# A change to a kernel

A Trainium2 kernel in raw Bass. Each change is traced through the code before it is run; then its result is given, and at the end why.

## The inputs

From the reference program:

~~~python
kernel_name = 'mk_conv_seq_d1_conv_nchw256_136b67'
_drawn_inputs = setup_inputs
def setup_inputs(seed: int = 0):
    np.random.seed(seed)
    _w = jnp.asarray
    def _rec_inputs():
        import jax
        import jax.numpy as jnp
        _gk = jax.random.key(seed)
        x = -0.0002928 + 1 * jax.random.normal(jax.random.fold_in(_gk, 1), (4, 256, 64, 64), jnp.float32)
        return x
    x = _rec_inputs()
    def _L0_conv_setup():
        import jax, jax.numpy as jnp
        import numpy as np
        B, C, H, W = (4, 256, 64, 64)
        CK = C // 8
        key = jax.random.key(seed)
        ks = jax.random.split(key, 9)
        s = 0.02
        return {'x': jax.random.normal(ks[0], (B, C, H, W), dtype=jnp.float32), 'Wq': jax.random.normal(ks[1], (CK, C), dtype=jnp.float32) * s, 'bq': jnp.zeros((CK,), dtype=jnp.float32), 'Wk': jax.random.normal(ks[2], (CK, C), dtype=jnp.float32) * s, 'bk': jnp.zeros((CK,), dtype=jnp.float32), 'Wv': jax.random.normal(ks[3], (C, C), dtype=jnp.float32) * s, 'bv': jnp.zeros((C,), dtype=jnp.float32), 'gamma': jnp.asarray(0.01, dtype=jnp.float32), 'Wf': jax.random.normal(ks[4], (C, 2 * C), dtype=jnp.float32) * s, 'bf': jnp.zeros((C,), dtype=jnp.float32)}
    _L0_conv_all = _L0_conv_setup()
    _L0_conv_in = {k: v for k, v in _L0_conv_all.items() if k in ('Wq', 'bq', 'Wk', 'bk', 'Wv', 'bv', 'gamma', 'Wf', 'bf', )}
    del _L0_conv_all
    return {
        "x": x,
        "L0_conv_Wq": _L0_conv_in["Wq"],
        "L0_conv_bq": _L0_conv_in["bq"],
        "L0_conv_Wk": _L0_conv_in["Wk"],
        "L0_conv_bk": _L0_conv_in["bk"],
        "L0_conv_Wv": _L0_conv_in["Wv"],
        "L0_conv_bv": _L0_conv_in["bv"],
        "L0_conv_gamma": _L0_conv_in["gamma"],
        "L0_conv_Wf": _L0_conv_in["Wf"],
        "L0_conv_bf": _L0_conv_in["bf"],
    }
def setup_inputs(seed=0):
    import zlib
    import numpy as np
    out = dict(_drawn_inputs(seed))
    spreads = {'L0_conv_bq': (0.0, 2.0),
     'L0_conv_bk': (0.0, 2.0),
     'L0_conv_bv': (0.0, 2.0),
     'L0_conv_bf': (0.0, 0.1)}
    factors = {'L0_conv_Wq': 25.934, 'L0_conv_Wk': 25.584, 'L0_conv_Wv': 25.517}
    for name, (base, spread) in spreads.items():
        noise = np.random.default_rng([zlib.crc32(name.encode()), seed]).standard_normal(out[name].shape)
        drawn = base * np.exp(spread * noise) if base else spread * noise
        out[name] = jnp.asarray(drawn.astype(out[name].dtype))
    for name, factor in factors.items():
        out[name] = (out[name] * factor).astype(out[name].dtype)
    return out
~~~

## The kernel

This version passes the check below.

~~~python
import concourse.bass as bass
from concourse import mybir
from contextlib import ExitStack
F32 = mybir.dt.float32
F32R = mybir.dt.float32r
ALU = mybir.AluOpType
ACT = mybir.ActivationFunctionType
AX_X = mybir.AxisListType.X
P = 128
W = 512
def attention_conv(nc, x, wkqT, wv, wf1T, wf2T, vectors, out):
    IMAGES, C_IN, N = x.shape
    CK = wkqT.shape[1] // 2
    VECTORS = vectors.shape[1]
    KT = C_IN // P
    CHUNKS = N // W
    JT = N // P
    JC = W // P
    I = 256
    BLOCKS = N // I
    IT = I // P
    JQ = 4
    QUADS = JT // JQ
    STEPS = BLOCKS * QUADS
    SLOTS = 12
    AHEAD = 12
    HALVES = 2 * STEPS
    BANKS = 3
    CV = C_IN + 2
    OUTS = 3
    R3 = 3 * CK
    SCALE = float(CK) ** -0.5
    assert C_IN == KT * P == 2 * P and R3 == 96 and CHUNKS == 8 and BLOCKS == 16 and QUADS == 8 and OUTS == 3
    BETWEEN = {2: 8, 3: 9, 4: 10, 5: 11}
    MADE = {q: k for k, q in enumerate((0, 1, 8, 2, 9, 3, 10, 4, 11, 5, 6, 7))}
    LAST_CONV = 2 * len(MADE) % BANKS + 2
    USES = [len(range(r, BLOCKS, OUTS)) for r in range(OUTS)]
    x_v = x.rearrange("b (k p) n -> b p k n", p=P)
    out_v = out.rearrange("b (k p) n -> b p k n", p=P)
    conv_d = nc.dram_tensor("conv_d", (IMAGES, C_IN, N), F32, kind="Internal").ap()
    conv_v = conv_d.rearrange("b (k p) n -> b p k n", p=P)
    with ExitStack() as ctx:
        def sb(name, shape, dt):
            return ctx.enter_context(nc.sbuf_tensor(name, shape, dt))
        def sem(name):
            return ctx.enter_context(nc.semaphore(name))
        keys = sb("keys", [R3, N], F32R)
        queries = sb("queries", [R3, N], F32R)
        val_hi = sb("val_hi", [P, JT, CV], F32R)
        val_lo = sb("val_lo", [P, JT, C_IN], F32R)
        raw = sb("raw", [P, SLOTS, JQ, I], F32)
        hi = sb("hi", [P, 2, JQ * I], F32R)
        lo = sb("lo", [P, 2, JQ * I], F32R)
        xf = sb("xf", [P, 2, KT, W], F32)
        conv_st = sb("conv_st", [P, KT, W], F32)
        result = sb("result", [P, OUTS, KT, I], F32)
        o_norm = sb("o_norm", [P, IT, C_IN], F32)
        top = sb("top", [P, 2, 2, I], F32)
        top_m = sb("top_m", [P, OUTS, I], F32)
        top_j = sb("top_j", [P, I], F32)
        top_col = sb("top_col", [P, IT], F32)
        inv = sb("inv", [P, IT], F32)
        ident = sb("ident", [P, P], F32)
        wvf_hi = sb("wvf_hi", [P, KT, C_IN], F32R)
        wvf_lo = sb("wvf_lo", [P, KT, C_IN], F32R)
        wf2_hi = sb("wf2_hi", [P, KT, C_IN], F32R)
        wf2_lo = sb("wf2_lo", [P, KT, C_IN], F32R)
        wkq_hi = sb("wkq_hi", [P, KT, 4, CK], F32R)
        wkq_lo = sb("wkq_lo", [P, KT, 4, CK], F32R)
        bkkqq = sb("bkkqq", [P, 1], F32)
        vec = sb("vec", [P, VECTORS], F32)
        bias = sb("bias", [P, KT], F32)
        bv_c, bf_c, gam = vec[:, 0:KT], vec[:, KT:2 * KT], vec[:, 2 * KT:2 * KT + 1]
        bkq = vec[:, 2 * KT + 1:2 * KT + 2]
        wv_raw = raw[:, 8, 0:2]
        wf1_raw = raw[:, 8, 2:4]
        wf2_raw = raw[:, 9, 0:2]
        wkq_raw = raw[:, 9, 2, 0:KT * 2 * CK].rearrange("p (k n) -> p k n", k=KT)
        wkq_twice = raw[:, 9, 2, 0:KT * 2 * CK].rearrange("p (u c) -> p u c", c=CK).unsqueeze(2).broadcast_to(
            (P, KT * 2, 2, CK))
        ps_s = ctx.enter_context(nc.psum_tensor("ps_s", [P, BANKS, 2, I], F32))
        ps_p = ctx.enter_context(nc.psum_tensor("ps_p", [P, 2, W], F32))
        ps_t = ctx.enter_context(nc.psum_tensor("ps_t", [P, W], F32))
        ps_o = ctx.enter_context(nc.psum_tensor("ps_o", [P, 2, W], F32))
        wkq_loaded, wvf_loaded, wf2_loaded = sem("wkq_loaded"), sem("wvf_loaded"), sem("wf2_loaded")
        vec_loaded = sem("vec_loaded")
        wkq_hi_done, wf2_hi_done, wvf_hi_done = sem("wkq_hi_done"), sem("wf2_hi_done"), sem("wvf_hi_done")
        wkq_split, wf2_split, wvf_split = sem("wkq_split"), sem("wf2_split"), sem("wvf_split")
        wvf_ready, id_zeroed, id_made, ones_done = sem("wvf_ready"), sem("id_zeroed"), sem("id_made"), sem("ones_done")
        x_loaded = [sem(f"x_loaded{i}") for i in range(2)]
        x_hi_done, x_split = sem("x_hi_done"), sem("x_split")
        kq_ready, bkq_spread = sem("kq_ready"), sem("bkq_spread")
        k_hi_done, q_hi_done, k_out, q_out = sem("k_hi_done"), sem("q_hi_done"), sem("k_out"), sem("q_out")
        conv_ready, conv_done = sem("conv_ready"), sem("conv_done")
        conv_stored = [sem(f"conv_stored{i}") for i in range(2)]
        v_ready, v_hi_done, v_free = sem("v_ready"), sem("v_hi_done"), sem("v_free")
        s_ready, raw_done, max_done = sem("s_ready"), sem("raw_done"), sem("max_done")
        top_j_done, top_t_ready, top_col_done = sem("top_j_done"), sem("top_t_ready"), sem("top_col_done")
        m_ready = sem("m_ready")
        m_done, sub0_done = sem("m_done"), sem("sub0_done")
        sub_done, hi_done, p_done, lo_done, pv_done = (
            sem("sub_done"), sem("hi_done"), sem("p_done"), sem("lo_done"), sem("pv_done"))
        o_half_ready = sem("o_half_ready")
        inv_done, o_scaled, o_turned, finished = sem("inv_done"), sem("o_scaled"), sem("o_turned"), sem("finished")
        conv_loaded = [sem(f"conv_loaded{i}") for i in range(OUTS)]
        stored = [sem(f"stored{i}") for i in range(OUTS)]
        def span(c):
            return slice(c * W, (c + 1) * W)
        def snap(eng, value):
            return value if isinstance(value, int) else eng.snap(value)
        def images(eng, project, attend, finish_last):
            def project_image(b, first):
                for c in range(CHUNKS):
                    project(b, c, first)
            def attend_image(b, last_image):
                attend(b, 0, 0, last_image)
                with eng.Fori(0, 4) as t:
                    for k in range(1, 4):
                        attend(b, t * 3 + k, k % 3, last_image)
                for n in range(13, BLOCKS):
                    attend(b, n, n % 3, last_image)
            project_image(0, True)
            with eng.Fori(0, IMAGES - 1) as b:
                attend_image(b, False)
                project_image(b + 1, False)
            attend_image(IMAGES - 1, True)
            finish_last(IMAGES)
        block = ctx.enter_context(nc.Block())
        @block.sync
        def _(sp):
            def load_x(b, c):
                sp.dma_start(xf[:, c % 2], x_v[bass.ds(b, 1), :, :, span(c)].rearrange(
                    "b p k n -> p (b k) n")).then_inc(x_loaded[c % 2], 16)
            def store_conv(b, c):
                for ot in range(KT):
                    sp.wait_ge(conv_done, b * (2 * CHUNKS) + (2 * c + ot + 1))
                    sp.dma_start(conv_v[bass.ds(b, 1), :, ot, span(c)].rearrange("b p n -> p (b n)"),
                                 conv_st[:, ot]).then_inc(conv_stored[ot], 16)
            def load_conv(b, n):
                sp.wait_ge(stored[n % OUTS], b * (16 * USES[n % OUTS]) + 16 * (n // OUTS + 1))
                sp.dma_start(result[:, n % OUTS], conv_v[bass.ds(b, 1), :, :, n * I:(n + 1) * I].rearrange(
                    "b p k n -> p (b k) n")).then_inc(conv_loaded[n % OUTS], 16)
            def store(b, n):
                sp.wait_ge(finished, b * BLOCKS + (n + 1))
                sp.dma_start(out_v[bass.ds(b, 1), :, :, n * I:(n + 1) * I].rearrange("b p k n -> p (b k) n"),
                             result[:, n % OUTS]).then_inc(stored[n % OUTS], 16)
            def project_image(b):
                for c in range(CHUNKS):
                    if c + 2 < CHUNKS:
                        sp.wait_ge(x_split, b * CHUNKS + (c + 1))
                        load_x(b, c + 2)
                    store_conv(b, c)
            def attend_image(b, last_image):
                if not last_image:
                    for c in range(2):
                        sp.wait_ge(x_split, b * CHUNKS + (CHUNKS - 1 + c))
                        load_x(b + 1, c)
                for i in range(2):
                    sp.wait_ge(conv_stored[i], b * (16 * CHUNKS) + 16 * CHUNKS)
                for n in range(OUTS):
                    load_conv(b, n)
                for n in range(BLOCKS):
                    store(b, n)
                    if n + OUTS < BLOCKS:
                        load_conv(b, n + OUTS)
            for i in range(OUTS):
                sp.sem_inc(stored[i], 16)
            load_x(0, 0)
            sp.dma_start(vec[:], vectors).then_inc(vec_loaded, 16)
            sp.dma_start(wf2_raw, wf2T.rearrange("(k p) n -> p k n", p=P)).then_inc(wf2_loaded, 16)
            sp.dma_start(wv_raw, wv.rearrange("(k p) n -> p k n", p=P)).then_inc(wvf_loaded, 16)
            sp.dma_start(wf1_raw, wf1T.rearrange("(k p) n -> p k n", p=P)).then_inc(wvf_loaded, 16)
            load_x(0, 1)
            project_image(0)
            with sp.Fori(0, IMAGES - 1) as b:
                attend_image(b, False)
                project_image(b + 1)
            attend_image(IMAGES - 1, True)
            for i in range(OUTS):
                sp.wait_ge(stored[i], IMAGES * (16 * USES[i]) + 16)
        @block.tensor
        def _(pe):
            def fold_weights():
                pe.wait_ge(wvf_loaded, 32)
                pe.wait_ge(vec_loaded, 16)
                for ct in range(KT):
                    for k in range(KT):
                        nc.tensor.matmul(ps_o[:, ct, 0:C_IN], wv_raw[:, k, ct * P:(ct + 1) * P], wf1_raw[:, k, :],
                                         start=(k == 0), stop=(k == KT - 1))
                for ot in range(KT):
                    for k in range(KT):
                        last = nc.tensor.matmul(ps_s[:, 0, ot, 0:1], wf1_raw[:, k, ot * P:(ot + 1) * P], bv_c[:, k:k + 1],
                                                start=(k == 0), stop=(k == KT - 1))
                last.then_inc(wvf_ready, 1)
            def warm_up():
                pe.wait_ge(id_made, 1)
                for _ in range(12):
                    nc.tensor.matmul(ps_t[:, 0:P], ident[:], ident[:], start=True, stop=True)
            def product3(dst, a_hi, a_lo, b_hi, b_lo, halfway=None):
                terms = [(a, b, k) for k in range(KT) for a, b in ((a_hi, b_hi), (a_hi, b_lo), (a_lo, b_hi))]
                for i, (a, b, k) in enumerate(terms):
                    if i == len(terms) // 2 and halfway:
                        halfway()
                    last = nc.tensor.matmul(dst, a(k), b(k), start=(i == 0), stop=(i == len(terms) - 1))
                return last
            def x_hi(c):
                return hi[:, c % 2].rearrange("p (k n) -> p k n", k=KT)
            def x_lo(c):
                return lo[:, c % 2].rearrange("p (k n) -> p k n", k=KT)
            def scores(base, made, bank, jq, n):
                for half in range(2):
                    h = 2 * made + half
                    if not isinstance(h, int) or h >= BANKS:
                        pe.wait_ge(max_done, base + (h - 2))
                    for jl in range(2):
                        j = jq * JQ + 2 * half + jl
                        last = nc.tensor.matmul(ps_s[:, (bank + half) % BANKS, jl], keys[:, j * P:(j + 1) * P],
                                                queries[:, bass.ds(n * I, I)], start=True, stop=True)
                    last.then_inc(s_ready, 1)
            def turn_top(B, done):
                if done is not None:
                    pe.wait_ge(finished, done)
                pe.wait_ge(top_j_done, B + 1)
                for i in range(IT):
                    last = nc.tensor.transpose(ps_t[:, i * P:(i + 1) * P], top_j[:, i * P:(i + 1) * P], ident[:])
                last.then_inc(top_t_ready, 1)
            def spread_top(B):
                pe.wait_ge(top_col_done, B + 1)
                for i in range(IT):
                    last = nc.tensor.transpose(ps_t[:, I + i * P:I + (i + 1) * P], top_col[:, i:i + 1].broadcast_to((P, P)), ident[:])
                last.then_inc(m_ready, 1)
            def turn_out(B):
                pe.wait_ge(o_scaled, B * IT)
                for i in range(IT):
                    for k in range(KT):
                        last = nc.tensor.transpose(ps_t[:, k * I + i * P:k * I + (i + 1) * P],
                                                   o_norm[:, i, k * P:(k + 1) * P], ident[:])
                last.then_inc(o_turned, 1)
            def project(b, c, first):
                C = snap(pe, b * CHUNKS + c)
                start = first and c == 0
                finishing = not first and c == 0
                last_chunk = c == CHUNKS - 1
                def project_kq(c, C):
                    pe.wait_ge(x_split, C + 1)
                    product3(ps_p[:, 0], lambda k: wkq_hi[:, k], lambda k: wkq_lo[:, k],
                             lambda k: x_hi(c)[:, k, :], lambda k: x_lo(c)[:, k, :]).then_inc(kq_ready, 1)
                def convolve(dst, ot, halfway=None):
                    product3(dst, lambda k: wf2_hi[:, k, ot * P:(ot + 1) * P],
                             lambda k: wf2_lo[:, k, ot * P:(ot + 1) * P],
                             lambda k: x_hi(c)[:, k, :], lambda k: x_lo(c)[:, k, :], halfway).then_inc(conv_ready, 1)
                def project_values(j):
                    if j % 2 == 0:
                        pe.wait_ge(v_free, C * 2 + (j // 2 + 1))
                    last = product3(ps_o[:, j // 2, (j % 2) * C_IN:(j % 2 + 1) * C_IN],
                                    lambda k: x_hi(c)[:, k, j * P:(j + 1) * P], lambda k: x_lo(c)[:, k, j * P:(j + 1) * P],
                                    lambda k: wvf_hi[:, k], lambda k: wvf_lo[:, k])
                    if j % 2:
                        last.then_inc(v_ready, 1)
                def early_scores(q):
                    scores(b * HALVES, MADE[q], 2 * MADE[q] % BANKS, q % QUADS, q // QUADS)
                if last_chunk:
                    pe.wait_ge(k_out, C + 1)
                    early_scores(c)
                    for j in range(JC):
                        project_values(j)
                    turn_top(b * BLOCKS, None)
                    pe.wait_ge(q_out, C + 1)
                    convolve(ps_p[:, 0], 0, lambda: spread_top(b * BLOCKS))
                    convolve(ps_s[:, LAST_CONV].rearrange("p j i -> p (j i)"), 1)
                    return
                if start:
                    warm_up()
                    pe.wait_ge(wkq_split, 1)
                elif finishing:
                    pe.wait_ge(lo_done, b * STEPS)
                else:
                    pe.wait_ge(k_out, C)
                project_kq(c, C)
                if start:
                    fold_weights()
                    pe.wait_ge(wf2_split, 1)
                    convolve(ps_t[:], 0)
                    pe.wait_ge(wvf_split, 1)
                    pe.wait_ge(ones_done, 1)
                if finishing:
                    turn_out(b * BLOCKS)
                project_values(0)
                project_values(1)
                if not start:
                    if finishing:
                        pe.wait_ge(finished, b * BLOCKS)
                    else:
                        pe.wait_ge(conv_done, C * 2)
                    convolve(ps_t[:], 0)
                project_values(2)
                project_values(3)
                pe.wait_ge(k_out, C + 1)
                pe.wait_ge(q_out, C + 1)
                if c in BETWEEN:
                    early_scores(BETWEEN[c])
                if c == CHUNKS - 2:
                    early_scores(c)
                    project_kq(c + 1, C + 1)
                    convolve(ps_p[:, 1], 1)
                else:
                    convolve(ps_p[:, 1], 1)
                    early_scores(c)
            def attend(b, n, r, last_image):
                B = snap(pe, b * BLOCKS + n)
                Q = snap(pe, B * QUADS)
                H = snap(pe, Q * 2)
                first, last_block = isinstance(n, int) and n == 0, isinstance(n, int) and n == BLOCKS - 1
                def scores_ahead(t):
                    if isinstance(n, int) and n * QUADS + t + AHEAD >= STEPS:
                        return
                    a = t + AHEAD
                    if first and t == 1:
                        pe.wait_ge(conv_done, b * (2 * CHUNKS) + 2 * CHUNKS)
                    for half in range(2):
                        pe.wait_ge(max_done, H + (2 * a + half - 2))
                        for jl in range(2):
                            j = a % QUADS * JQ + 2 * half + jl
                            last = nc.tensor.matmul(ps_s[:, (2 * (QUADS * r + a) + half) % BANKS, jl],
                                                    keys[:, j * P:(j + 1) * P],
                                                    queries[:, bass.ds((n + a // QUADS) * I, I)], start=True, stop=True)
                        last.then_inc(s_ready, 1)
                def values(t, i, v, p, width, opens, closes):
                    for jl in range(JQ):
                        j = t * JQ + jl
                        last = nc.tensor.matmul(ps_o[:, i, 0:width], p[:, t % 2, jl * I + i * P:jl * I + (i + 1) * P],
                                                v[:, j, 0:width], start=opens and jl == 0, stop=closes and jl == JQ - 1,
                                                skip_group_check=True)
                    return last
                def lead(t, i):
                    if t == 0:
                        if first:
                            pe.wait_ge(v_free, b * (2 * CHUNKS) + (2 * CHUNKS + 1 + i))
                        else:
                            pe.wait_ge(o_scaled, B * IT + (i + 1 - IT))
                    values(t, i, val_hi, hi, CV, t == 0, False)
                    values(t, i, val_lo, hi, C_IN, False, False)
                def trail(t, i):
                    last = values(t, i, val_hi, lo, CV, False, t == QUADS - 1)
                    if i == IT - 1:
                        last.then_inc(pv_done, 1)
                    elif t == QUADS - 1:
                        last.then_inc(o_half_ready, 1)
                for t in range(QUADS):
                    pe.wait_ge(hi_done, Q + (t + 1))
                    lead(t, 0)
                    if t == 0 and not first:
                        scores_ahead(t)
                        pe.wait_ge(lo_done, Q + (t + 1))
                        trail(t, 0)
                        lead(t, 1)
                        trail(t, 1)
                    elif t == QUADS - 1:
                        pe.wait_ge(lo_done, Q + (t + 1))
                        trail(t, 0)
                        scores_ahead(t)
                        lead(t, 1)
                        trail(t, 1)
                    else:
                        lead(t, 1)
                        if t == 1 and not first:
                            pe.wait_ge(m_done, B + 1)
                            turn_out(B)
                        if t == 5 and not last_block:
                            spread_top(B + 1)
                        scores_ahead(t)
                        pe.wait_ge(lo_done, Q + (t + 1))
                        trail(t, 0)
                        trail(t, 1)
                        if t == 4 and not last_block:
                            turn_top(B + 1, None if first else B)
            def finish_last(b):
                turn_out(b * BLOCKS)
            images(pe, project, attend, finish_last)
        @block.scalar
        def _(act):
            act.dma_start(wkq_raw, wkqT.rearrange("(k p) n -> p k n", p=P)).then_inc(wkq_loaded, 16)
            act.wait_ge(id_made, 1)
            nc.scalar.activation(inv[:, 0:1], ident[:, 0:1], ACT.Exp)
            act.wait_ge(wkq_loaded, 16)
            nc.scalar.activation(wkq_hi[:].rearrange("p k (u r) c -> p (k u) r c", r=2), wkq_twice, ACT.Copy).then_inc(wkq_hi_done, 1)
            def split_x(b, c):
                act.wait_ge(x_loaded[c % 2], b * (8 * CHUNKS) + 16 * (c // 2 + 1))
                nc.scalar.activation(hi[:, c % 2], xf[:, c % 2].rearrange("p k n -> p (k n)"),
                                     ACT.Copy).then_inc(x_hi_done, 1)
            def keep_scores(base, made, bank, slot):
                for half in range(2):
                    act.wait_ge(s_ready, base + (2 * made + half + 1))
                    nc.scalar.activation(raw[:, slot, 2 * half:2 * half + 2], ps_s[:, (bank + half) % BANKS],
                                         ACT.Copy).then_inc(raw_done, 1)
            def keep_top(B, r):
                act.wait_ge(m_ready, B + 1)
                nc.scalar.activation(top_m[:, r], ps_t[:, I:2 * I], ACT.Copy).then_inc(m_done, 1)
            def project(b, c, first):
                C = snap(act, b * CHUNKS + c)
                start = first and c == 0
                finishing = not first and c == 0
                last_chunk = c == CHUNKS - 1
                def kq_hi(c, C):
                    act.wait_ge(kq_ready, C + 1)
                    nc.scalar.activation(keys[0:2 * CK, span(c)], ps_p[0:2 * CK, 0], ACT.Identity,
                                         bias=bkkqq[0:2 * CK]).then_inc(k_hi_done, 1)
                    for to in (0, 2 * CK):
                        last = nc.scalar.activation(queries[to:to + CK, span(c)], ps_p[2 * CK:R3, 0], ACT.Identity,
                                                    bias=bkkqq[2 * CK:R3])
                    last.then_inc(q_hi_done, 1)
                def conv_out(src, ot, C=C):
                    act.wait_ge(conv_ready, C * 2 + (ot + 1))
                    if not start:
                        act.wait_ge(conv_stored[ot], C * 16)
                    nc.scalar.activation(conv_st[:, ot], src, ACT.Identity, bias=bias[:, ot:ot + 1]).then_inc(conv_done, 1)
                def values_out(h):
                    act.wait_ge(v_ready, C * 2 + (h + 1))
                    nc.scalar.activation(val_hi[:, c * JC + 2 * h:c * JC + 2 * h + 2, 0:C_IN],
                                         ps_o[:, h].rearrange("p (j c) -> p j c", j=2), ACT.Copy).then_inc(v_hi_done, 1)
                def early_scores(q):
                    keep_scores(b * HALVES, MADE[q], 2 * MADE[q] % BANKS, q)
                if last_chunk:
                    early_scores(c)
                    conv_out(ps_p[:, 1], 1, C - 1)
                    values_out(0)
                    values_out(1)
                    keep_top(b * BLOCKS, 0)
                    conv_out(ps_p[:, 0], 0)
                    act.wait_ge(sub0_done, b + 1)
                    exponential_hi(0, 0)
                    act.wait_ge(conv_done, C * 2 + 1)
                    exponential(b * STEPS, 0, 0)
                    conv_out(ps_s[:, LAST_CONV].rearrange("p j i -> p (j i)"), 1)
                    return
                if start:
                    split_x(0, 0)
                    act.wait_ge(wf2_loaded, 16)
                    nc.scalar.activation(wf2_hi[:], wf2_raw, ACT.Copy).then_inc(wf2_hi_done, 1)
                    act.wait_ge(vec_loaded, 16)
                    act.wait_ge(bkq_spread, 1)
                kq_hi(c, C)
                if start:
                    act.wait_ge(wvf_ready, 1)
                    nc.scalar.activation(wvf_hi[:], ps_o[:, :, 0:C_IN], ACT.Copy, scale=gam).then_inc(wvf_hi_done, 1)
                    act.wait_ge(wvf_split, 1)
                if finishing:
                    act.wait_ge(pv_done, b * STEPS)
                elif not start:
                    act.wait_ge(conv_ready, C * 2)
                split_x(b, c + 1)
                values_out(0)
                conv_out(ps_t[:], 0)
                values_out(1)
                if c in BETWEEN:
                    early_scores(BETWEEN[c])
                if c == CHUNKS - 2:
                    early_scores(c)
                    kq_hi(c + 1, C + 1)
                else:
                    conv_out(ps_p[:, 1], 1)
                    early_scores(c)
            def exponential_hi(t, slot):
                nc.scalar.activation(hi[:, t % 2], raw[:, slot].rearrange("p j i -> p (j i)"), ACT.Exp,
                                     scale=SCALE).then_inc(hi_done, 1)
            def exponential(Q, t, slot):
                if not (isinstance(Q, int) and Q + t == 0):
                    act.wait_ge(lo_done, Q + t)
                nc.scalar.activation(ps_p[:].rearrange("p h n -> p (h n)"), raw[:, slot].rearrange("p j i -> p (j i)"),
                                     ACT.Exp, scale=SCALE).then_inc(p_done, 1)
            def attend(b, n, r, last_image):
                B = snap(act, b * BLOCKS + n)
                Q = snap(act, B * QUADS)
                H = snap(act, Q * 2)
                first, last_block = isinstance(n, int) and n == 0, isinstance(n, int) and n == BLOCKS - 1
                for t in range(QUADS):
                    if t < QUADS - 1 or not last_block:
                        if first and t == 0:
                            act.wait_ge(conv_ready, b * (2 * CHUNKS) + 2 * CHUNKS)
                        else:
                            act.wait_ge(pv_done, Q + t)
                        act.wait_ge(sub_done, Q + (t + 2))
                        exponential_hi(t + 1, (QUADS * r + t + 1) % SLOTS)
                        exponential(Q, t + 1, (QUADS * r + t + 1) % SLOTS)
                    elif not last_image:
                        act.wait_ge(pv_done, Q + t)
                        split_x(b + 1, 0)
                    if t == 5 and not last_block:
                        keep_top(B + 1, (r + 1) % OUTS)
                    if not (isinstance(n, int) and n * QUADS + t + AHEAD >= STEPS):
                        keep_scores(H, t + AHEAD, 2 * (QUADS * r + t + AHEAD) % BANKS, (QUADS * r + t) % SLOTS)
            images(act, project, attend, lambda b: None)
        @block.vector
        def _(dve):
            nc.vector.memset(val_hi[:, :, C_IN:CV].bitcast(F32), 1.0).then_inc(ones_done, 1)
            dve.wait_ge(wkq_hi_done, 1)
            nc.vector.tensor_tensor(wkq_lo[:].rearrange("p k (u r) c -> p (k u) r c", r=2), wkq_twice,
                                    wkq_hi[:].bitcast(F32).rearrange("p k (u r) c -> p (k u) r c", r=2), ALU.subtract).then_inc(wkq_split, 1)
            def spread_bkq():
                dve.wait_ge(vec_loaded, 16)
                for g, u in enumerate((0, 0, 1, 1)):
                    last = nc.vector.tensor_copy(bkkqq[g * CK:(g + 1) * CK], bkq[u * CK:(u + 1) * CK])
                last.then_inc(bkq_spread, 1)
            def setup_wf2():
                dve.wait_ge(wf2_hi_done, 1)
                nc.vector.tensor_tensor(wf2_lo[:], wf2_raw, wf2_hi[:].bitcast(F32), ALU.subtract).then_inc(wf2_split, 1)
            def setup_values():
                dve.wait_ge(wvf_hi_done, 1)
                nc.vector.scalar_tensor_tensor(wvf_lo[:], ps_o[:, :, 0:C_IN], gam, wvf_hi[:].bitcast(F32),
                                               ALU.mult, ALU.subtract)
                nc.vector.scalar_tensor_tensor(bias[:], ps_s[:, 0, 0:KT, 0], gam, bf_c, ALU.mult, ALU.add).then_inc(wvf_split, 1)
            dve.sem_inc(v_free, 2)
            def split_x(C, c):
                dve.wait_ge(x_hi_done, C + 1)
                nc.vector.tensor_tensor(lo[:, c % 2], xf[:, c % 2].rearrange("p k n -> p (k n)"), hi[:, c % 2].bitcast(F32),
                                        ALU.subtract).then_inc(x_split, 1)
            def fold_scores(base, made, bank, old, new, halves=(0, 1)):
                for half in halves:
                    h = 2 * made + half
                    scores = ps_s[:, (bank + half) % BANKS]
                    dve.wait_ge(raw_done, base + (h + 1))
                    if half == 0 and old is None:
                        nc.vector.tensor_copy(top[:, new], scores).then_inc(max_done, 1)
                    else:
                        dve.wait_ge(max_done, base + h)
                        nc.vector.tensor_tensor(top[:, new], scores, top[:, new if half else old],
                                                ALU.max).then_inc(max_done, 1)
            def reduce_top(folded):
                dve.wait_ge(max_done, folded)
                nc.vector.tensor_tensor(top_j[:], top[:, 0, 0], top[:, 0, 1], ALU.max).then_inc(top_j_done, 1)
            def reduce_turned(B):
                dve.wait_ge(top_t_ready, B + 1)
                nc.vector.tensor_reduce(top_col[:].unsqueeze(2), ps_t[:, 0:I].rearrange("p (i j) -> p i j", i=IT), AX_X,
                                        ALU.max).then_inc(top_col_done, 1)
            def subtract_first(B):
                dve.wait_ge(m_done, B + 1)
                nc.vector.tensor_tensor(raw[:, 0], raw[:, 0], ps_t[:, I:2 * I].unsqueeze(1).broadcast_to((P, JQ, I)),
                                        ALU.subtract).then_inc(sub0_done, 1)
            def split_p(Q, t):
                dve.wait_ge(p_done, Q + (t + 1))
                nc.vector.tensor_tensor(lo[:, t % 2], ps_p[:].rearrange("p h n -> p (h n)"), hi[:, t % 2].bitcast(F32),
                                        ALU.subtract).then_inc(lo_done, 1)
            def normalise(B, i, first=False):
                if i == 0:
                    dve.wait_ge(o_half_ready, B + 1)
                else:
                    dve.wait_ge(pv_done, B * QUADS + QUADS)
                nc.vector.reciprocal(inv[:, i:i + 1], ps_o[:, i, C_IN:C_IN + 1]).then_inc(inv_done, 1)
                dve.wait_ge(inv_done, B * IT + (i + 1))
                if i == 0 and not first:
                    dve.wait_ge(o_turned, B)
                nc.vector.tensor_scalar(o_norm[:, i], ps_o[:, i, 0:C_IN], inv[:, i:i + 1], None,
                                        ALU.mult).then_inc(o_scaled, 1)
            def add_conv(B, r, loaded):
                dve.wait_ge(o_turned, B + 1)
                dve.wait_ge(conv_loaded[r], loaded)
                nc.vector.tensor_tensor(result[:, r], ps_t[:].rearrange("p (k n) -> p k n", k=KT), result[:, r],
                                        ALU.add).then_inc(finished, 1)
            def finish_image(b):
                normalise(b * BLOCKS - 1, 1)
                add_conv(b * BLOCKS - 1, 0, b * (16 * USES[0]))
            def project(b, c, first):
                C = snap(dve, b * CHUNKS + c)
                start = first and c == 0
                finishing = not first and c == 0
                last_chunk = c == CHUNKS - 1
                def kq_lo(c, C):
                    dve.wait_ge(k_hi_done, C + 1)
                    nc.vector.scalar_tensor_tensor(keys[2 * CK:R3, span(c)], ps_p[0:CK, 0], bkkqq[0:CK],
                                                   keys[0:CK, span(c)].bitcast(F32), ALU.add,
                                                   ALU.subtract).then_inc(k_out, 1)
                    dve.wait_ge(q_hi_done, C + 1)
                    nc.vector.scalar_tensor_tensor(queries[CK:2 * CK, span(c)], ps_p[2 * CK:R3, 0], bkkqq[2 * CK:R3],
                                                   queries[2 * CK:R3, span(c)].bitcast(F32), ALU.add,
                                                   ALU.subtract).then_inc(q_out, 1)
                def values_lo(h):
                    dve.wait_ge(v_hi_done, C * 2 + (h + 1))
                    j2 = slice(c * JC + 2 * h, c * JC + 2 * h + 2)
                    nc.vector.tensor_tensor(val_lo[:, j2, :], ps_o[:, h].rearrange("p (j c) -> p j c", j=2),
                                            val_hi[:, j2, 0:C_IN].bitcast(F32), ALU.subtract).then_inc(v_free, 1)
                def early_scores(q):
                    fold_scores(b * HALVES, MADE[q], 2 * MADE[q] % BANKS, None if q % QUADS == 0 else q // QUADS, q // QUADS)
                if last_chunk:
                    early_scores(c)
                    reduce_top(b * HALVES + 2 * MADE[c] + 2)
                    values_lo(0)
                    reduce_turned(b * BLOCKS)
                    values_lo(1)
                    subtract_first(b * BLOCKS)
                    split_p(b * STEPS, 0)
                    return
                if start:
                    spread_bkq()
                    split_x(0, 0)
                    setup_wf2()
                if finishing:
                    normalise(b * BLOCKS - 1, 1)
                    add_conv(b * BLOCKS - 1, 0, b * (16 * USES[0]))
                kq_lo(c, C)
                if start:
                    setup_values()
                split_x(C + 1, c + 1)
                values_lo(0)
                values_lo(1)
                if c in BETWEEN:
                    early_scores(BETWEEN[c])
                early_scores(c)
                if c == CHUNKS - 2:
                    kq_lo(c + 1, C + 1)
            def attend(b, n, r, last_image):
                B = snap(dve, b * BLOCKS + n)
                Q = snap(dve, B * QUADS)
                H = snap(dve, Q * 2)
                first, last_block = isinstance(n, int) and n == 0, isinstance(n, int) and n == BLOCKS - 1
                for t in range(QUADS):
                    if t == 0 and not first:
                        normalise(B - 1, 1)
                        if not (isinstance(n, int) and n * QUADS + AHEAD > STEPS):
                            fold_scores(H, AHEAD - 1, 2 * (QUADS * r + AHEAD - 1) % BANKS, 0, 0, (1,))
                    if t == 2 and not first:
                        before = (r + OUTS - 1) % OUTS
                        use = (n - 1) // OUTS if isinstance(n, int) else (n - 1 - before) // OUTS
                        add_conv(B - 1, before, b * (16 * USES[before]) + (use * 16 + 16))
                    if t == 4 and not last_block:
                        reduce_top(H + 2 * 2 * QUADS)
                    if t == 5 and not last_block:
                        reduce_turned(B + 1)
                    if t == QUADS - 1:
                        normalise(B, 0, first)
                    if t < QUADS - 1 or not last_block:
                        split_p(Q, t + 1)
                    elif not last_image:
                        split_x(snap(dve, b * CHUNKS + CHUNKS), 0)
                    if not (isinstance(n, int) and n * QUADS + t + AHEAD >= STEPS):
                        q = (t + AHEAD) % QUADS
                        old = None if q == 0 else 1 if first and t == 0 else 0
                        if q == 0:
                            dve.wait_ge(top_j_done, B + 2)
                        fold_scores(H, t + AHEAD, 2 * (QUADS * r + t + AHEAD) % BANKS, old, 0,
                                    (0,) if t == QUADS - 1 else (0, 1))
            images(dve, project, attend, finish_image)
        @block.gpsimd
        def _(pool):
            nc.gpsimd.memset(ident[:], 0.0).then_inc(id_zeroed, 1)
            pool.wait_ge(id_zeroed, 1)
            nc.gpsimd.affine_select(out=ident[:], in_=ident[:], compare_op=ALU.not_equal, fill=1.0, base=0,
                                    pattern=[[-1, P]], channel_multiplier=1).then_inc(id_made, 1)
            def subtract_top(r, slot):
                nc.gpsimd.tensor_tensor(raw[:, slot], raw[:, slot], top_m[:, r].unsqueeze(1).broadcast_to((P, JQ, I)),
                                        ALU.subtract).then_inc(sub_done, 1)
            def project(b, c, first):
                if c == CHUNKS - 1:
                    pool.wait_ge(m_done, b * BLOCKS + 1)
                    pool.sem_inc(sub_done, 1)
                    subtract_top(0, 1)
            def attend(b, n, r, last_image):
                B = snap(pool, b * BLOCKS + n)
                last_block = isinstance(n, int) and n == BLOCKS - 1
                for t in range(QUADS):
                    slot = (QUADS * r + t + 2) % SLOTS
                    if t < QUADS - 2:
                        subtract_top(r, slot)
                    elif not last_block:
                        if t == QUADS - 2:
                            pool.wait_ge(m_done, B + 2)
                        subtract_top((r + 1) % OUTS, slot)
            images(pool, project, attend, lambda b: None)
def kernel(**inputs):
    import numpy as np
    import concourse.bacc as bacc
    from concourse.bass_utils import run_bass_kernel_spmd
    x = np.asarray(inputs["x"])
    images, c, h, w = x.shape
    arg = {name.removeprefix("L0_conv_"): np.asarray(a) for name, a in inputs.items()}
    vectors = np.zeros((P, 2 * (c // P) + 2), np.float32)
    vectors[:, 0:c // P] = arg["bv"].reshape(-1, P).T
    vectors[:, c // P:2 * (c // P)] = arg["bf"].reshape(-1, P).T
    vectors[:, -2] = arg["gamma"]
    vectors[:, -1] = np.concatenate([arg["bk"], arg["bq"], arg["bk"], arg["bq"]])
    arrays = {
        "x": x.reshape(images, c, h * w),
        "wkqT": np.concatenate([arg["Wk"], arg["Wq"]]).T,
        "wv": arg["Wv"],
        "wf1T": arg["Wf"][:, :c].T, "wf2T": arg["Wf"][:, c:].T,
        "vectors": vectors,
    }
    arrays = {name: np.ascontiguousarray(a) for name, a in arrays.items()}
    nc = bacc.Bacc("TRN2", target_bir_lowering=False, num_devices=1)
    args = [nc.dram_tensor(name, a.shape, mybir.dt.from_np(a.dtype), kind="ExternalInput").ap()
            for name, a in arrays.items()]
    out = nc.dram_tensor("out", (images, c, h * w), F32, kind="ExternalOutput").ap()
    attention_conv(nc, *args, out)
    result = run_bass_kernel_spmd(nc, [arrays], core_ids=[0])
    return result.results[0]["out"].reshape(images, c, h, w)
~~~

## The check

Each version is built for the chip and then run in the instruction-level simulator with its race detector on. The run must end, and the outputs must be finite and agree with the reference within bounds. A version can fail by a data race, a semaphore race, a deadlock, NaN or inf, wrong values, a read of memory that it has not written, or a refusal by the build. The simulator fills memory that was never written with NaN and refuses most reads of bytes that still belong to an earlier tile.

## Change 1, to the kernel above

~~~diff
--- before.py
+++ after.py
@@ -58,7 +58,11 @@
         top = sb("top", [P, 2, 2, I], F32)
         top_m = sb("top_m", [P, OUTS, I], F32)
         top_j = sb("top_j", [P, I], F32)
-        top_col = sb("top_col", [P, IT], F32)
+        top_turned = sb("top_turned", [P, I], F32)
+        top_group = sb("top_group", [P, I // 32], F32)
+        top_over = sb("top_over", [P // 2, I // 32], F32)
+        top_half = sb("top_half", [P // 2, I // 32], F32)
+        top_all = sb("top_all", [P, I // 32], F32)
         inv = sb("inv", [P, IT], F32)
         ident = sb("ident", [P, P], F32)
         wvf_hi = sb("wvf_hi", [P, KT, C_IN], F32R)
@@ -95,8 +99,9 @@
         conv_stored = [sem(f"conv_stored{i}") for i in range(2)]
         v_ready, v_hi_done, v_free = sem("v_ready"), sem("v_hi_done"), sem("v_free")
         s_ready, raw_done, max_done = sem("s_ready"), sem("raw_done"), sem("max_done")
-        top_j_done, top_t_ready, top_col_done = sem("top_j_done"), sem("top_t_ready"), sem("top_col_done")
-        m_ready = sem("m_ready")
+        top_j_done, top_t_done, top_group_done = sem("top_j_done"), sem("top_t_done"), sem("top_group_done")
+        half_over, half_done, quarter_over = sem("half_over"), sem("half_done"), sem("quarter_over")
+        quarter_done, half_filled, top_all_done = sem("quarter_done"), sem("half_filled"), sem("top_all_done")
         m_done, sub0_done = sem("m_done"), sem("sub0_done")
         sub_done, hi_done, p_done, lo_done, pv_done = (
             sem("sub_done"), sem("hi_done"), sem("p_done"), sem("lo_done"), sem("pv_done"))
@@ -217,18 +222,6 @@
                         last = nc.tensor.matmul(ps_s[:, (bank + half) % BANKS, jl], keys[:, j * P:(j + 1) * P],
                                                 queries[:, bass.ds(n * I, I)], start=True, stop=True)
                     last.then_inc(s_ready, 1)
-            def turn_top(B, done):
-                if done is not None:
-                    pe.wait_ge(finished, done)
-                pe.wait_ge(top_j_done, B + 1)
-                for i in range(IT):
-                    last = nc.tensor.transpose(ps_t[:, i * P:(i + 1) * P], top_j[:, i * P:(i + 1) * P], ident[:])
-                last.then_inc(top_t_ready, 1)
-            def spread_top(B):
-                pe.wait_ge(top_col_done, B + 1)
-                for i in range(IT):
-                    last = nc.tensor.transpose(ps_t[:, I + i * P:I + (i + 1) * P], top_col[:, i:i + 1].broadcast_to((P, P)), ident[:])
-                last.then_inc(m_ready, 1)
             def turn_out(B):
                 pe.wait_ge(o_scaled, B * IT)
                 for i in range(IT):
@@ -264,9 +257,9 @@
                     early_scores(c)
                     for j in range(JC):
                         project_values(j)
-                    turn_top(b * BLOCKS, None)
-                    pe.wait_ge(q_out, C + 1)
-                    convolve(ps_p[:, 0], 0, lambda: spread_top(b * BLOCKS))
+                    pe.wait_ge(conv_done, C * 2 - 1)
+                    convolve(ps_t[:], 0)
+                    pe.wait_ge(max_done, b * HALVES + 2 * len(MADE))
                     convolve(ps_s[:, LAST_CONV].rearrange("p j i -> p (j i)"), 1)
                     return
                 if start:
@@ -364,16 +357,11 @@
                     else:
                         lead(t, 1)
                         if t == 1 and not first:
-                            pe.wait_ge(m_done, B + 1)
                             turn_out(B)
-                        if t == 5 and not last_block:
-                            spread_top(B + 1)
                         scores_ahead(t)
                         pe.wait_ge(lo_done, Q + (t + 1))
                         trail(t, 0)
                         trail(t, 1)
-                        if t == 4 and not last_block:
-                            turn_top(B + 1, None if first else B)
             def finish_last(b):
                 turn_out(b * BLOCKS)
             images(pe, project, attend, finish_last)
@@ -393,9 +381,6 @@
                     act.wait_ge(s_ready, base + (2 * made + half + 1))
                     nc.scalar.activation(raw[:, slot, 2 * half:2 * half + 2], ps_s[:, (bank + half) % BANKS],
                                          ACT.Copy).then_inc(raw_done, 1)
-            def keep_top(B, r):
-                act.wait_ge(m_ready, B + 1)
-                nc.scalar.activation(top_m[:, r], ps_t[:, I:2 * I], ACT.Copy).then_inc(m_done, 1)
             def project(b, c, first):
                 C = snap(act, b * CHUNKS + c)
                 start = first and c == 0
@@ -425,8 +410,7 @@
                     conv_out(ps_p[:, 1], 1, C - 1)
                     values_out(0)
                     values_out(1)
-                    keep_top(b * BLOCKS, 0)
-                    conv_out(ps_p[:, 0], 0)
+                    conv_out(ps_t[:], 0)
                     act.wait_ge(sub0_done, b + 1)
                     exponential_hi(0, 0)
                     act.wait_ge(conv_done, C * 2 + 1)
@@ -485,8 +469,6 @@
                     elif not last_image:
                         act.wait_ge(pv_done, Q + t)
                         split_x(b + 1, 0)
-                    if t == 5 and not last_block:
-                        keep_top(B + 1, (r + 1) % OUTS)
                     if not (isinstance(n, int) and n * QUADS + t + AHEAD >= STEPS):
                         keep_scores(H, t + AHEAD, 2 * (QUADS * r + t + AHEAD) % BANKS, (QUADS * r + t) % SLOTS)
             images(act, project, attend, lambda b: None)
@@ -528,13 +510,19 @@
             def reduce_top(folded):
                 dve.wait_ge(max_done, folded)
                 nc.vector.tensor_tensor(top_j[:], top[:, 0, 0], top[:, 0, 1], ALU.max).then_inc(top_j_done, 1)
+            def turn_top(B):
+                dve.wait_ge(top_j_done, B + 1)
+                nc.vector.transpose(top_turned[:], top_j[:]).then_inc(top_t_done, 1)
             def reduce_turned(B):
-                dve.wait_ge(top_t_ready, B + 1)
-                nc.vector.tensor_reduce(top_col[:].unsqueeze(2), ps_t[:, 0:I].rearrange("p (i j) -> p i j", i=IT), AX_X,
-                                        ALU.max).then_inc(top_col_done, 1)
+                dve.wait_ge(top_t_done, B + 1)
+                nc.vector.tensor_reduce(top_group[:].unsqueeze(2), top_turned[:].rearrange("p (u k) -> p u k", k=32), AX_X,
+                                        ALU.max).then_inc(top_group_done, 1)
+            def spread_top(B, r):
+                dve.wait_ge(top_all_done, B + 1)
+                nc.vector.transpose(top_m[:, r], top_all[:].unsqueeze(2).broadcast_to((P, I // 32, 32))).then_inc(m_done, 1)
             def subtract_first(B):
                 dve.wait_ge(m_done, B + 1)
-                nc.vector.tensor_tensor(raw[:, 0], raw[:, 0], ps_t[:, I:2 * I].unsqueeze(1).broadcast_to((P, JQ, I)),
+                nc.vector.tensor_tensor(raw[:, 0], raw[:, 0], top_m[:, 0].unsqueeze(1).broadcast_to((P, JQ, I)),
                                         ALU.subtract).then_inc(sub0_done, 1)
             def split_p(Q, t):
                 dve.wait_ge(p_done, Q + (t + 1))
@@ -583,10 +571,12 @@
                 if last_chunk:
                     early_scores(c)
                     reduce_top(b * HALVES + 2 * MADE[c] + 2)
+                    turn_top(b * BLOCKS)
+                    reduce_turned(b * BLOCKS)
                     values_lo(0)
-                    reduce_turned(b * BLOCKS)
+                    spread_top(b * BLOCKS, 0)
+                    subtract_first(b * BLOCKS)
                     values_lo(1)
-                    subtract_first(b * BLOCKS)
                     split_p(b * STEPS, 0)
                     return
                 if start:
@@ -623,8 +613,11 @@
                         add_conv(B - 1, before, b * (16 * USES[before]) + (use * 16 + 16))
                     if t == 4 and not last_block:
                         reduce_top(H + 2 * 2 * QUADS)
+                        turn_top(B + 1)
                     if t == 5 and not last_block:
                         reduce_turned(B + 1)
+                    if t == 6 and not last_block:
+                        spread_top(B + 1, (r + 1) % OUTS)
                     if t == QUADS - 1:
                         normalise(B, 0, first)
                     if t < QUADS - 1 or not last_block:
@@ -645,12 +638,26 @@
             pool.wait_ge(id_zeroed, 1)
             nc.gpsimd.affine_select(out=ident[:], in_=ident[:], compare_op=ALU.not_equal, fill=1.0, base=0,
                                     pattern=[[-1, P]], channel_multiplier=1).then_inc(id_made, 1)
+            def top_across(B):
+                pool.wait_ge(top_group_done, B + 1)
+                nc.gpsimd.tensor_tensor(top_over[:], top_group[P // 2:P], top_group[P // 2:P], ALU.max).then_inc(half_over, 1)
+                pool.wait_ge(half_over, B + 1)
+                nc.gpsimd.tensor_tensor(top_half[:], top_group[0:P // 2], top_over[:], ALU.max).then_inc(half_done, 1)
+                pool.wait_ge(half_done, B + 1)
+                nc.gpsimd.tensor_tensor(top_over[0:32], top_half[32:64], top_half[32:64], ALU.max).then_inc(quarter_over, 1)
+                pool.wait_ge(quarter_over, B + 1)
+                nc.gpsimd.tensor_tensor(top_all[0:32], top_half[0:32], top_over[0:32], ALU.max).then_inc(quarter_done, 1)
+                pool.wait_ge(quarter_done, B + 1)
+                nc.gpsimd.tensor_tensor(top_all[32:64], top_all[0:32], top_all[0:32], ALU.max).then_inc(half_filled, 1)
+                pool.wait_ge(half_filled, B + 1)
+                nc.gpsimd.tensor_tensor(top_all[64:P], top_all[0:64], top_all[0:64], ALU.max).then_inc(top_all_done, 1)
             def subtract_top(r, slot):
                 nc.gpsimd.tensor_tensor(raw[:, slot], raw[:, slot], top_m[:, r].unsqueeze(1).broadcast_to((P, JQ, I)),
                                         ALU.subtract).then_inc(sub_done, 1)
             def project(b, c, first):
                 if c == CHUNKS - 1:
-                    pool.wait_ge(m_done, b * BLOCKS + 1)
+                    top_across(b * BLOCKS)
+                    pool.wait_ge(sub0_done, b + 1)
                     pool.sem_inc(sub_done, 1)
                     subtract_top(0, 1)
             def attend(b, n, r, last_image):
@@ -662,6 +669,7 @@
                         subtract_top(r, slot)
                     elif not last_block:
                         if t == QUADS - 2:
+                            top_across(B + 1)
                             pool.wait_ge(m_done, B + 2)
                         subtract_top((r + 1) % OUTS, slot)
             images(pool, project, attend, lambda b: None)
~~~

### Trace

1. Hunks in order.
 - SBUF: `top_col` goes; `top_turned` [P,256], `top_group` [P,8], `top_over`/`top_half` [64,8] and `top_all` [P,8] come.
 - Semaphores: `top_t_ready`, `top_col_done`, `m_ready` go; eight come.
 - PE: `turn_top`/`spread_top` go.
 - PE last chunk: the first convolution moves from `ps_p[:, 0]` to `ps_t`, behind `conv_done >= C*2-1`; the second waits on `max_done`; the `q_out` wait goes.
 - PE attend: waits on `m_done`, `finished`, `top_j_done` go.
 - ACT: `keep_top` goes; `conv_out` reads `ps_t`.
 - DVE: `turn_top`, new `reduce_turned`, `spread_top`; `subtract_first` reads `top_m[:, 0]`; `values_lo(1)` moves later.
 - Pool: `top_across`; `project` waits on `sub0_done`.

2. Arithmetic of the new maximum. The DVE transposes 32×32 blocks in place, so `top_turned[32g+a, 32u+k] = top_j[32g+k, 32u+a]`. Reducing k gives `top_group[32g+a, u]`, the maximum in group g for query 32u+a. Pool folds partitions 64..127 onto 0..63, then 32..63 onto 0..31, giving `top_all[a,u]`, and fills 32..63, then 64..127. In the second transpose the input at (32g+k, u, a) is `top_all[32g+k, u]`, so `top_m[32g+a, 32u+k]` is the maximum for query 32u+k on every partition. That is the column-wise value the old path spread, and max is exact.

3. Legality. Are the Pool operands allowed? All are SBUF, which respects the no-PSUM rule. Both inputs of each `tensor_tensor` start on one partition (64/64, 0/0, 32/32); only the output is shifted, at starts 0, 32 and 64. The Trainium skill's GPSIMD page warns that a Pool instruction reading partitions another core wrote needs a semaphore wait; each of the six steps is preceded by one. The DVE transpose has 128 partitions and 256 columns, both multiples of 32. Its second input has shape (P,8,32) with step 0 against a (P,256) output: the element counts match, but the Trainium skill does not say whether the builder wants equal ranks. This remains a small open risk.

4. Space. Large tensors: keys and queries 32768, values 65792, raw 49152, hi/lo 16384, xf 8192, conv_st 4096, result 6144, o_norm 2048, top 4096, top_m 3072, top_j 1024, ident 512, folded weights 8192, wkq 2048: 203520 bytes. The new ones add about 1.2 KiB and stay under about 208 KiB with over 7 KiB spare.

5. `ps_t` in the last chunk. Could PE overwrite chunk 6's convolution before ACT reads it? In image 0, C=7 and the wait is 13. Chunks 0..5 give 12, and chunk 6's `conv_out(ps_t[:], 0)` gives 13. ACT increments 14 with `conv_out(ps_p[:, 1], 1, C - 1)`, then waits for `conv_ready` 15 before reading `ps_t`. PE's two last convolutions give 15 and 16. Counts fit.

6. `ps_s` bank 2. LAST_CONV = 24 % 3 + 2 = 2. The last early scores are made=11, halves 22 and 23, banks 1 and 2. `pe.wait_ge(max_done, b * HALVES + 2 * len(MADE))` is 24, reached after DVE's fold of half 23, itself behind `raw_done` 24. This replaces the lost `top_j_done` wait. The next bank-2 scores are half 26, t=1, behind `conv_done` 16.

7. `ps_p`. The old convolution behind `q_out` kept ACT from overwriting `ps_p[:, 0]` while DVE's `kq_lo(7)` reads it. Is that gone? ACT now reaches `exponential` after `act.wait_ge(sub0_done, b + 1)`, and `subtract_first` follows `kq_lo(7)` in the strict-FIFO DVE queue. `ps_p[:, 1]` was read by ACT at count 2C, and ACT waits for `conv_done` 2C+1. Both banks are closed.

8. Lost `q_out` on PE. Chunk 7's low queries are first needed for block 14. PE's `max_done` 24 wait is met only by folds that DVE issues after `kq_lo(7)`. The high queries precede them on ACT, and that DVE step waited for `q_hi_done`. Ordered.

9. `hi` and `lo`. `exponential_hi(0, 0)` writes `hi[:, 0]`, last read by chunk 6's second convolution, covered by `conv_ready` 14. Chunk 7's `hi[:, 1]` is protected by `act.wait_ge(conv_ready, b * (2 * CHUNKS) + 2 * CHUNKS)` at attend t=0.

10. `ps_t` in attend. Without `finished`, `turn_out(B)` could overwrite what `add_conv(B-2)` reads. It waits for `o_scaled` B*2, whose last increment is `normalise(B-1, 1)` at DVE t=0 of block B, after `add_conv(B-2)` at t=2 of block B-1. For block 1, the earlier reader is ACT's chunk 7 `conv_out`; PE waited for `conv_done` 16 in block 0, t=1. At an image's start the same `o_scaled` wait holds, and the convolution then waits for `finished`. The maximum no longer touches `ps_t`, so the dropped `m_done` wait guards nothing.

11. `top_m` reuse. At block B, t=6, DVE writes slot (r+1)%3, read by Pool for block B-2. DVE first waits for `top_all_done` B+2; Pool issues that chain at its own t=6, after all those subtractions. In the next image slot 0 was used by block 15, t=0..5, and Pool's next `top_across` is again later. `subtract_first` waits for `m_done`.

12. Scratch reuse. DVE rewrites `top_group` for B+1 only after `spread_top(B)` saw Pool's last step. `top_over[0:32]` is rewritten after `half_done`. `top_all` for B+1 is rewritten after `top_group_done`, issued behind `spread_top(B)`. `top_turned` is likewise read before its next write. `top` is still protected by `top_j_done` B+2 at t=4.

13. Pool reads of `raw`. At t=6 of block B, step 8 needs ACT's copies; `m_done` comes from DVE, which folded all of block B+1 after its `raw_done` waits. `sub_done` per image is 2 + 15*8 + 6 = 128 = STEPS, and the manual increment now lies behind `sub0_done`, hence behind earlier subtractions through ACT and DVE.

14. Deadlock. Block B: Pool t=0..5 raises `sub_done` to Q+8, enough for ACT through t=6. DVE t=5 gives `top_group_done`; Pool t=6 answers; DVE t=6 spreads; Pool subtracts step 8, Q+9, which ACT t=7 wants. In the last chunk DVE reduces, does `values_lo(0)`, spreads, subtracts, then `values_lo(1)`. ACT's `sub0_done` wait lies after both `values_out`. PE's second convolution needs only `max_done`. `v_free` 17 and 18 arrive before `split_p(0)`. No cycle appears; block 15 skips on all engines alike.

15. Weighing. No order that the removed waits gave is lost. The riskiest new access is ACT's write of `ps_p[:, 0]` without `q_out`, closed by `act.wait_ge(sub0_done, b + 1)`. The residue is whether the build takes the mixed-rank, step-0 transpose. A pass is forecast.

Verdict before the run: it passes the check (chance of passing: 77 in 100).

### Result

The version was refused by the build.

~~~text
AssertionError: tensor_tensor on nc.gpsimd: max with in0 dt.float32, in1 dt.float32 and out dt.float32 has no Pool-engine datapath: with a floating-point out the Pool engine runs only pow, or add, subtract and mult on floating-point inputs (neuron-cc: NCC_IBIR766 "the Pool engine only supports pow/add/subtract/mult for float TensorTensor", or NCC_IXCG966 / NCC_IXCG083 when in0 is a 32- or 64-bit integer); use nc.vector.tensor_tensor
  line 127, in images: project_image(0, True)
  line 119, in project_image: project(b, c, first)
  line 659, in project: top_across(b * BLOCKS)
  line 643, in top_across: nc.gpsimd.tensor_tensor(top_over[:], top_group[P // 2:P], top_group[P // 2:P], ALU.max).then_inc(half_over, 1)
~~~

## Trying a fix

The message refuses `max` on `nc.gpsimd.tensor_tensor` with float32 inputs and output: there Pool has only pow, add, subtract and mult. Its line 643 is the first of `top_across`, reached through line 659 in `project`. Step 3 checked memory space, partitions and waits of these instructions, but not the operation. The change added six such calls: two fold maxima and four copies written as `max` of a tensor with itself. All six would be refused; `subtract_top` uses `subtract` and is allowed. A repair needs an engine with float32 maximum that can also write to another start partition. Vector has both: `fold_scores` takes maxima and `spread_bkq` shifts by quadrants. Moving the whole chain in front of `spread_top` keeps the new maximum off PE, ACT and `ps_t`, and keeps every wait between dependent steps.

~~~diff
--- before.py
+++ after.py
@@ -518,5 +518,19 @@
                 nc.vector.tensor_reduce(top_group[:].unsqueeze(2), top_turned[:].rearrange("p (u k) -> p u k", k=32), AX_X,
                                         ALU.max).then_inc(top_group_done, 1)
+            def top_across(B):
+                dve.wait_ge(top_group_done, B + 1)
+                nc.vector.tensor_tensor(top_over[:], top_group[P // 2:P], top_group[P // 2:P], ALU.max).then_inc(half_over, 1)
+                dve.wait_ge(half_over, B + 1)
+                nc.vector.tensor_tensor(top_half[:], top_group[0:P // 2], top_over[:], ALU.max).then_inc(half_done, 1)
+                dve.wait_ge(half_done, B + 1)
+                nc.vector.tensor_tensor(top_over[0:32], top_half[32:64], top_half[32:64], ALU.max).then_inc(quarter_over, 1)
+                dve.wait_ge(quarter_over, B + 1)
+                nc.vector.tensor_tensor(top_all[0:32], top_half[0:32], top_over[0:32], ALU.max).then_inc(quarter_done, 1)
+                dve.wait_ge(quarter_done, B + 1)
+                nc.vector.tensor_tensor(top_all[32:64], top_all[0:32], top_all[0:32], ALU.max).then_inc(half_filled, 1)
+                dve.wait_ge(half_filled, B + 1)
+                nc.vector.tensor_tensor(top_all[64:P], top_all[0:64], top_all[0:64], ALU.max).then_inc(top_all_done, 1)
             def spread_top(B, r):
+                top_across(B)
                 dve.wait_ge(top_all_done, B + 1)
                 nc.vector.transpose(top_m[:, r], top_all[:].unsqueeze(2).broadcast_to((P, I // 32, 32))).then_inc(m_done, 1)
@@ -639,17 +653,4 @@
             nc.gpsimd.affine_select(out=ident[:], in_=ident[:], compare_op=ALU.not_equal, fill=1.0, base=0,
                                     pattern=[[-1, P]], channel_multiplier=1).then_inc(id_made, 1)
-            def top_across(B):
-                pool.wait_ge(top_group_done, B + 1)
-                nc.gpsimd.tensor_tensor(top_over[:], top_group[P // 2:P], top_group[P // 2:P], ALU.max).then_inc(half_over, 1)
-                pool.wait_ge(half_over, B + 1)
-                nc.gpsimd.tensor_tensor(top_half[:], top_group[0:P // 2], top_over[:], ALU.max).then_inc(half_done, 1)
-                pool.wait_ge(half_done, B + 1)
-                nc.gpsimd.tensor_tensor(top_over[0:32], top_half[32:64], top_half[32:64], ALU.max).then_inc(quarter_over, 1)
-                pool.wait_ge(quarter_over, B + 1)
-                nc.gpsimd.tensor_tensor(top_all[0:32], top_half[0:32], top_over[0:32], ALU.max).then_inc(quarter_done, 1)
-                pool.wait_ge(quarter_done, B + 1)
-                nc.gpsimd.tensor_tensor(top_all[32:64], top_all[0:32], top_all[0:32], ALU.max).then_inc(half_filled, 1)
-                pool.wait_ge(half_filled, B + 1)
-                nc.gpsimd.tensor_tensor(top_all[64:P], top_all[0:64], top_all[0:64], ALU.max).then_inc(top_all_done, 1)
             def subtract_top(r, slot):
                 nc.gpsimd.tensor_tensor(raw[:, slot], raw[:, slot], top_m[:, r].unsqueeze(1).broadcast_to((P, JQ, I)),
@@ -657,5 +658,4 @@
             def project(b, c, first):
                 if c == CHUNKS - 1:
-                    top_across(b * BLOCKS)
                     pool.wait_ge(sub0_done, b + 1)
                     pool.sem_inc(sub_done, 1)
@@ -670,5 +670,4 @@
                     elif not last_block:
                         if t == QUADS - 2:
-                            top_across(B + 1)
                             pool.wait_ge(m_done, B + 2)
                         subtract_top((r + 1) % OUTS, slot)
~~~

No float maximum remains on Pool, and each Vector instruction's inputs start on one partition. Semaphore counts and space stay equal. The new risk is `top_m` reuse, formerly ordered by Pool's `top_all_done`: Vector's `p_done` waits follow ACT's `sub_done` waits, which cover block B-2's subtractions. `top_all` reuse is covered by the same path from `m_done`. Vector never waits on Pool for the maximum, so no cycle is added. The step-0 transpose and scheduling checks remain possible hidden faults; passing is likely. Chance of passing: 80 in 100.

The patched version passed the check.

The run confirms that the build takes the chain on Vector, the step-0 transpose included, and that the values and ordering pass; it was not run on a chip. The patch removes the fault and adds no semaphore wait beyond the chain's own, but the six steps now also stand in Vector's queue order. It gives up Pool's share of the maximum. Before the run the text said that a repair needs one engine that has the maximum and can also shift partitions. That was too strong: only the two folds need a maximum, while the other four instructions merely copy and could be written with another operation. The chain could also follow `reduce_turned`, before `values_lo(0)` and at `t == 5`.

## Why change 1 failed

The deciding rule, which the builder enforces and its message attributes to neuron-cc, goes by engine, operation and dtype together: a float `tensor_tensor` on Pool has no maximum. Before the change these lines were protected by where the work stood. PE moved the values between partitions with transposes, every `ALU.max` was on `nc.vector`, and Pool's only `tensor_tensor` was the `ALU.subtract` in `subtract_top`. The run showed no second fault behind the refusal.

On a chip. The build refuses this version, so no program exists and nothing reaches a chip.

The trace in hindsight. Step 3 went wrong. It asks "Are the Pool operands allowed?" and answers with memory, start partitions and semaphore waits. The operation and the dtype were never tested, so `ALU.max` on F32 was assumed to be something Pool can execute.

The printed code gave a reason to ask. The only `tensor_tensor` operation that the passing kernel gives to Pool is `ALU.subtract`, while every `ALU.max` stands on `nc.vector`. The `ALU.max` in `top_across` was therefore a new pair of engine and operation. Its legality needed a rule, and none was cited.

Step 15 repeats the miss by ranking the write of `ps_p[:, 0]` as the riskiest access and the transpose as the only build risk. The step-0, mixed-rank transpose is unchanged in the patched version, and the build accepts it. The recounts of space (203520 bytes plus 1152 new ones) and of `sub_done` (2 + 120 + 6 = 128) hold.

To carry over. When a change moves arithmetic to the Pool engine, check each instruction's operation together with its dtypes against what that engine executes, besides memory and partitions. Here a float `tensor_tensor` on Pool may be pow, add, subtract or mult, and a float `tensor_tensor` max goes to the Vector engine.
